# A change to a kernel

A Trainium2 kernel in raw Bass. Each change is traced through the code before it is run; then its result is given, and at the end why.

## The inputs

From the reference program:

~~~python
kernel_name = 'mk_lm_tower_d1_tok_ids512_r4_3669be'
~~~

The reference program's inputs, by name, type and shape:

~~~text
x: int32 [8, 512]
L0_tok_emb_weight: float32 [125, 128]
L0_tok_conv_weight: float32 [128, 1, 2]
L0_attn_init_states: float32 [4, 64]
L0_attn_A: float32 [64, 64]
L0_attn_B: float32 [128, 256]
L0_attn_C: float32 [256, 128]
L0_attn_D: float32 [128, 128]
L0_ffn_ln_g: float32 [128]
L0_ffn_ln_b: float32 [128]
L0_ffn_attn_w: float32 [128, 128]
L0_ffn_attn_b: float32 [128]
L0_ffn_gate_w: float32 [8, 128]
L0_ffn_fc1_w: float32 [8, 512, 128]
L0_ffn_fc1_b: float32 [8, 512]
L0_ffn_fc2_w: float32 [8, 128, 512]
L0_ffn_fc2_b: float32 [8, 128]
L0_ffn_next_w: float32 [128, 128]
L0_ffn_next_b: float32 [128]
~~~

## The kernel

This version passes the check below. Parts that the changes do not touch are left out, as marked.

~~~python
from contextlib import ExitStack
import concourse.bass as bass
import numpy as np
from concourse import mybir
ALU = mybir.AluOpType
ACT = mybir.ActivationFunctionType
AX = mybir.AxisListType
F32 = mybir.dt.float32
BF16 = mybir.dt.bfloat16
F32R = mybir.dt.float32r
I32 = mybir.dt.int32
P = 128
NB = 8
L = 512
T = 16
NCH = L // T
NG = 2
GB = NB // NG
VOC = 125
NH, DH = 4, 64
NP = NH * DH // P
CH = 128
NE, HID = 8, 512
HC = HID // P
TQ = P // NCH
NQ = T // TQ
EXT = T + 1
HALF = L // 2
QMAX = 127.0
EPS = 1e-5
ROUND = 12582912.0
E2 = float(np.exp(np.float32(2.0)))
NS = 2
LEVELS = NCH.bit_length() - 1
PA_COLS = dict(a=P, at=P, b=NP * P, init=NP, ln_g=1, ln_b=1, attn_b=1, next_b=1,
               fc1_b=NE * HC, fc2_b=NE)
PC_COLS = dict(ident=P, iota=1)
PB_COLS = dict(nw=CH, c=NP * CH, d=CH, attn=CH)
def spans(cols):
    out, at = {}, 0
    for name, n in cols.items():
        out[name] = slice(at, at + n)
        at += n
    return out, at
PA, PA_N = spans(PA_COLS)
PB, PB_N = spans(PB_COLS)
PC, PC_N = spans(PC_COLS)
def build(nc, ids, rows, emb, conv, pack_a, pack_b, pack_c, sel, fc1, fc2, out):
    with ExitStack() as ctx:
        def sb(name, shape, dt=F32):
            return ctx.enter_context(nc.sbuf_tensor(name, shape, dt))
        def sem(name):
            return ctx.enter_context(nc.semaphore(name))
        ids_i = sb("ids_i", [2 * NB, EXT * NCH // 2], I32)
        ids_b = sb("ids_b", [2 * NB, EXT * NCH // 2], BF16)
        rowsel = sb("rowsel", [2 * NB, 2 * NB, P], BF16)
        emb_w = sb("emb_w", [VOC, CH])
        conv_w = sb("conv_w", [P, 2 * CH])
        pa = sb("pa", [P, PA_N])
        pc = sb("pc", [P, PC_N])
        pb = sb("pb", [P, PB_N])
        sel_f = sb("sel_f", [NS * NQ * NH, NQ * NP * P])
        sel_r = sb("sel_r", [NS * NQ * NH, NQ * NP * P], F32R)
        fc1_w = sb("fc1_w", [P, NE * HID])
        fc2_w = sb("fc2_w", [P, NE * HID])
        out_w = sb("out_w", [P, NE, HC, CH])
        ones1 = sb("ones1", [1, P])
        neg_half = sb("neg_half", [P, 2 * NQ])
        inv_e = sb("inv_e", [P, 1])
# ... lines 70 to 73 left out
        scale_e = sb("scale_e", [P, 1])
        scale_c = sb("scale_c", [P, 1])
        scale_h = sb("scale_h", [P, 1])
        q_e = sb("q_e", [VOC, CH])
        q_c = sb("q_c", [P, 2 * CH])
        prod = sb("prod", [VOC, 2, CH])
        tab = sb("tab", [VOC, 2, 2, CH], BF16)
        onehot = sb("onehot", [VOC, 2, EXT * NCH], BF16)
        h = sb("h", [P, NB, NQ * CH])
        st1 = sb("st1", [P, 2, NQ, 6])
        mv1 = sb("mv1", [P, NB, NQ, 2])
        rstd1 = sb("rstd1", [P, NB, NQ])
        shift1 = sb("shift1", [P, NB, NQ])
        tmp1 = sb("tmp1", [P, 2, NQ])
        u = sb("u", [P, 2, NQ * CH])
        uT = sb("uT", [P, NB, T, NCH])
        pw = sb("pw", [P, T + 1, P])
        pw_t = sb("pw_t", [P, T.bit_length(), P])
        pk = sb("pk", [P, LEVELS, P])
        pk_t = sb("pk_t", [P, LEVELS, P])
        attn_g = sb("attn_g", [P, CH])
        attn_c = sb("attn_c", [P, 1])
        out_c = sb("out_c", [P, NE])
        X = sb("X", [P, NG, NP * GB, T, NCH])
        corr = sb("corr", [P, 2, NP * GB, NCH])
        E = sb("E", [P, NG, NP * GB, NCH])
        amax = sb("amax", [P, 2, NQ, NH])
        rcp = sb("rcp", [P, 2, NQ * NH])
        r_s = sb("r_s", [P, 2, NS, NQ * NH])
        r_T = sb("r_T", [NS * NQ * NH, 2, P], F32R)
        xh = sb("xh", [P, 2, NP, L])
        st2 = sb("st2", [P, 2, NQ, 6])
        mv2 = sb("mv2", [P, NB, NQ, 2])
        sq = sb("sq", [P, 2, 4, NQ])
        rstd2 = sb("rstd2", [P, NB, 2, NQ])
        xp = sb("xp", [P, 2, NQ * CH])
        xpT = sb("xpT", [P, 2, L])
        xa = sb("xa", [P, 2, NQ * CH])
        xaT = sb("xaT", [P, 2, 2, HALF])
        hid = sb("hid", [P, 2, HC, HALF])
        gel = sb("gel", [P, 2, L])
        res = sb("res", [P, 2, L])
        bank = [ctx.enter_context(nc.psum_tensor(f"bank{n}", [P, 512], F32)) for n in range(8)]
        bank_rt = bank[4][0:NS * NQ * NH, 0:P]
        ident = pc[:, PC["ident"]]
        ld_ids, ld_emb, ld_pa, ld_pb = sem("ld_ids"), sem("ld_emb"), sem("ld_pa"), sem("ld_pb")
        ld_pc, ld_sel, ld_fc1, ld_fc2 = sem("ld_pc"), sem("ld_sel"), sem("ld_fc1"), sem("ld_fc2")
        sel_ready, v2_ready, ld_conv = sem("sel_ready"), sem("v2_ready"), sem("ld_conv")
        pool_const = sem("pool_const")
        pool_link, dve_link = sem("pool_link"), sem("dve_link")
# ... lines 124 to 132 left out
        prep_done, prep_ready = sem("prep_done"), sem("prep_ready")
        step_done, x_ready = [sem(f"step_done{g}") for g in range(NG)], [sem(f"x_ready{g}") for g in range(NG)]
        fused_done, fused_ready, corr_ready = sem("fused_done"), sem("fused_ready"), sem("corr_ready")
# ... lines 136 to 139 left out
        rt_done, rT_ready, R_done, xh_ready = sem("rt_done"), sem("rT_ready"), sem("R_done"), sem("xh_ready")
# ... lines 141 to 143 left out
            sem("xp_t_done"), sem("xpT_ready"), sem("attn_done"), sem("xa_ready"))
        xa_t_done, xaT_ready = sem("xa_t_done"), sem("xaT_ready")
        fc1_done, hid_ready, o_done, gel_ready = sem("fc1_done"), sem("hid_ready"), sem("o_done"), sem("gel_ready")
        h2_t_done, res_ready = sem("h2_t_done"), sem("res_ready")
        stored = [sem("stored0"), sem("stored1")]
        def powers(n0, n1):
            return pw[:, n0:n1 + 1, :].rearrange("p n m -> p (n m)")
# ... lines 151 to 165 left out
            prev, prev_t = pk[:, lv, :], pk_t[:, lv, :]
        N_POW = len(prep)
        N_PREP = N_POW + 1
        def step_of(n):
            return pw[:, T, :] if n == 0 else pk[:, n, :]
        def ks_src(g, lv):
            return E[:, g, :, 0:NCH - 2 ** lv]
        def ks_dst(g, lv):
            return E[:, g, :, 2 ** lv:NCH]
        def ks_bank(g, lv):
            n = NP * GB * (NCH - 2 ** lv)
            return bank[(2, 3)[g]][:, 0:n].rearrange("p (a k) -> p a k", a=NP * GB)
        def x_step(g, i):
            return X[:, g, :, i, :]
        def expert(b, half):
            return (2 * b + half) % NE
        G0_FIRST = 6
        G0_ROUND = 3
        G0_FRONT = G0_ROUND * (NB + 2 - G0_FIRST)
        def embed_round_steps(b):
            return range(G0_ROUND * (b - G0_FIRST), G0_ROUND * (b - G0_FIRST + 1)) if b >= G0_FIRST else ()
        WITH_SECOND = T // 2
# ... lines 188 to 190 left out
        def group1_at(j, n):
            return group1_work[8 * (j + 3) + n]
        P2_BANKS = ((4, 5, 0, 1), (6, 7))
        def fused_at(j, n):
            slots = ((-3, 2), (-3, 4), (-3, 6), (-2, 0), (-2, 3), (-2, 6), (-1, 0), (-1, 3))
            return slots.index((j, n)) if (j, n) in slots else None
        def max_slot(j):
            return 0 if j == -3 else 4
        def second_bank(g, i):
            return bank[P2_BANKS[g][i % len(P2_BANKS[g])]][:, 0:NP * GB * NCH]
        assert len(group1_work) == 24
        with nc.Block() as block:
            @block.sync
            def _(sp):
                sp.dma_start(emb_w[:], emb).then_inc(ld_emb, 16)
                sp.dma_start(ids_i[:], ids).then_inc(ld_ids, 16)
                sp.dma_start(rowsel[:].rearrange("r j p -> r (j p)"), rows).then_inc(ld_ids, 16)
                sp.dma_start(pa[:], pack_a).then_inc(ld_pa, 16)
                sp.dma_start(pw[:, 1, :], pack_a[:, PA["a"]]).then_inc(ld_pa, 16)
                sp.dma_start(pb[:], pack_b).then_inc(ld_pb, 16)
                sp.dma_start(fc2_w[:].rearrange("p (e m) -> p e m", e=NE), fc2).then_inc(ld_fc2, 16)
                sp.dma_start(sel_f[:], sel).then_inc(ld_sel, 16)
                sp.dma_start(fc1_w[:], fc1).then_inc(ld_fc1, 16)
                for b in range(NB):
                    sp.wait_ge(res_ready, b + 1)
                    sp.dma_start(out[b], res[:, b % 2, :]).then_inc(stored[b % 2], 16)
                for s in range(2):
                    sp.wait_ge(stored[s], 16 * (NB // 2))
            @block.gpsimd
            def _(pool):
                nc.gpsimd.memset(ones1[:], 1.0).then_inc(pool_const, 1)
                nc.gpsimd.memset(neg_half[:], -0.5).then_inc(pool_const, 1)
                link = [0]
                def chained(ins):
                    link[0] += 1
                    ins.then_inc(pool_link, 1)
                    pool.wait_ge(pool_link, link[0])
                pool.wait_ge(pool_const, 2)
                pool.wait_ge(ld_pa, 32)
                for g in range(NG):
                    for a in range(NP):
                        nc.gpsimd.tensor_copy(E[:, g, a * GB:(a + 1) * GB, 0],
                                              pa[:, PA["init"]][:, a:a + 1].broadcast_to([P, GB])).then_inc(init_ready, 1)
                for b in range(NB):
                    pool.wait_ge(mv1_ready, b + 1)
                    r = rstd1[:, b, :]
                    chained(nc.gpsimd.tensor_scalar(tmp1[:, 0, :], mv1[:, b, :, 1], EPS, None, ALU.add))
                    chained(nc.gpsimd.tensor_tensor(r, tmp1[:, 0, :], neg_half[:, 0:NQ], ALU.pow))
                    chained(nc.gpsimd.tensor_tensor(tmp1[:, 1, :], mv1[:, b, :, 0], r, ALU.mult))
                    nc.gpsimd.tensor_scalar(shift1[:, b, :], tmp1[:, 1, :], -1.0, None, ALU.mult).then_inc(rstd1_ready, 1)
                pool.wait_ge(ld_sel, 16)
                nc.gpsimd.tensor_copy(sel_r[:], sel_f[:]).then_inc(sel_ready, 1)
                for j in range(-3, NB - 2):
                    for n in range(8):
                        if j < 0:
                            what, i = group1_at(j, n)
                            if what == "second":
                                pool.wait_ge(corr_ready, i + 1)
                                nc.gpsimd.tensor_tensor(x_step(1, i), x_step(1, i), corr[:, i % 2],
                                                        ALU.add).then_inc(x2_ready[1], 1)
                        b = j + 2
                        if n == 5 and b >= 0:
                            pool.wait_ge(v2_ready, b + 1)
                            nc.gpsimd.tensor_tensor(rstd2[:, b, :, :].rearrange("p s q -> p (s q)"),
                                                    sq[:, b % 2, 2:4, :].rearrange("p s q -> p (s q)"), neg_half[:],
                                                    ALU.pow).then_inc(rstd2_ready, 1)
            @block.scalar
            def _(act):
                act.dma_start(conv_w[:], conv[0:1, :].broadcast_to([P, 2 * CH])).then_inc(ld_conv, 16)
                act.dma_start(pc[:], pack_c).then_inc(ld_pc, 16)
                act.wait_ge(pool_const, 1)
                nc.scalar.activation(warm[:], ones1[0:1, 0:1], ACT.Gelu)
                def copy_out_prep(t):
                    act.wait_ge(prep_done, t + 1)
                    src = bank[4 + t % 2]
                    if t < N_POW:
                        dst = prep[t][0]
                        nc.scalar.activation(dst, src[:, 0:dst.shape[1]], ACT.Copy).then_inc(prep_ready, 1)
                    else:
                        nc.scalar.activation(attn_c[:], src[:, 0:1], ACT.Identity, bias=pa[:, PA["attn_b"]])
                        nc.scalar.activation(out_c[:], src[:, 1:1 + NE], ACT.Identity,
                                             bias=pa[:, PA["next_b"]]).then_inc(prep_ready, 1)
                def copy_step(g, i):
                    act.wait_ge(step_done[g], i + 1)
                    src = bank[6 + i % 2][:, 0:NP * GB * NCH].rearrange("p (a k) -> p a k", k=NCH)
                    nc.scalar.activation(x_step(g, i), src, ACT.Copy).then_inc(x_ready[g], 1)
                    if i == T - 1:
                        nc.scalar.activation(E[:, g, :, 1:NCH],
                                             src[:, :, 0:NCH - 1],
                                             ACT.Copy).then_inc(ends_ready[g], 1)
                copied = 0
                act.wait_ge(ld_pa, 32)
                for b in range(NB + 2):
# ... lines 284 to 295 left out
                    if 1 <= b <= NB:
# ... lines 297 to 299 left out
                        if b >= 3:
                            act.wait_ge(u_t_done, b - 2)
                        for q in range(NQ // 2, NQ):
                            s = slice(q * CH, (q + 1) * CH)
                            last = nc.scalar.activation(u[:, (b - 1) % 2, s], h[:, b - 1, s], ACT.Identity,
                                                        scale=rstd1[:, b - 1, q:q + 1], bias=shift1[:, b - 1, q:q + 1])
                        last.then_inc(u_act_ready, 1)
                    for i in embed_round_steps(b):
                        copy_step(0, i)
                for i in range(G0_FRONT, T):
                    copy_step(0, i)
                    for t in range(copied, min(copied + 2, N_PREP)):
                        copy_out_prep(t)
                        copied = t + 1
                for lv in range(LEVELS):
                    copy_step(1, lv)
                    if copied < N_PREP:
                        copy_out_prep(copied)
                        copied += 1
                for i in range(LEVELS, G1_LEFT):
                    copy_step(1, i)
                for j in range(-3, NB):
                    for n in range(8):
                        if j < 0:
# ... lines 324 to 326 left out
                            if what == "second":
                                act.wait_ge(p2_done[1], i + 1)
                                if i >= 2:
                                    act.wait_ge(x2_ready[1], i - 1)
                                nc.scalar.activation(corr[:, i % 2], second_bank(1, i).rearrange(
                                    "p (a k) -> p a k", k=NCH), ACT.Copy).then_inc(corr_ready, 1)
                            e = fused_at(j, n)
                            if e is not None:
                                act.wait_ge(fused_done, e + 1)
                                nc.scalar.activation(out_w[:, e, :, :].rearrange("p c o -> p (c o)"), bank[5][:],
                                                     ACT.Copy).then_inc(fused_ready, 1)
                        if j >= 0:
                            half, c = divmod(n, HC)
                            act.wait_ge(fc1_done, 8 * j + n + 1)
                            if j >= 1:
                                act.wait_ge(o_done, 2 * (j - 1) + half + 1)
                            e = expert(j, half)
                            nc.scalar.activation(hid[:, half, c, :], bank[5 + n % 2][:, 0:HALF], ACT.Gelu,
                                                 bias=pa[:, PA["fc1_b"]][:, e * HC + c:e * HC + c + 1]
                                                 ).then_inc(hid_ready, 1)
                        b = j + 1
                        if n == 0 and 0 <= b < NB:
                            act.wait_ge(xp_t_done, b + 1)
                            if b >= 2:
                                act.wait_ge(attn_done, b - 1)
                            nc.scalar.activation(xpT[:, b % 2, :], bank[3][:], ACT.Copy).then_inc(xpT_ready, 1)
                        if n == 7 and 0 <= b < NB:
                            act.wait_ge(xa_t_done, b + 1)
                            if b >= 2:
                                act.wait_ge(fc1_done, 8 * (b - 1))
                            nc.scalar.activation(
                                xaT[:, b % 2, :, :].rearrange("p s (i k) -> p s i k", i=T),
                                bank[3][:].rearrange("p (i s k) -> p s i k", i=T, s=2),
                                ACT.Identity, bias=attn_c[:]).then_inc(xaT_ready, 1)
                        b = j + 3
                        if n == 7 and b < NB:
                            act.wait_ge(rt_done, b + 1)
                            if b >= 2:
                                act.wait_ge(R_done, 2 * (b - 1))
                            nc.scalar.activation(r_T[:, b % 2, :], bank_rt, ACT.Copy).then_inc(rT_ready, 1)
                    if j >= 0:
# ... lines 368 to 377 left out
            def _(dve):
                link = [0]
                def chained(ins):
                    link[0] += 1
                    ins.then_inc(dve_link, 1)
                    dve.wait_ge(dve_link, link[0])
# ... lines 384 to 409 left out
                def one_hot(b):
                    for s in range(2):
                        n = 2 * b + s
                        dve.wait_ge(idb_done, n + 1)
                        if b >= 2:
                            dve.wait_ge(gat_done, b - 1)
                        w = EXT * NCH // 2
                        nc.vector.tensor_scalar(onehot[:, b % 2, s * w:(s + 1) * w], bank[n % 2][0:VOC, 0:w],
                                                pc[0:VOC, PC["iota"]], None, ALU.is_equal).then_inc(oh_ready, 1)
                def normalise(dst, src, b, mv, rstd):
                    for q in range(NQ):
                        s = slice(q * CH, (q + 1) * CH)
                        last = nc.vector.tensor_scalar(dst[:, b % 2, s], src[:, b, s], mv[:, b, q, 0:1],
                                                       rstd[:, b, 0, q:q + 1], ALU.subtract, ALU.mult)
                    return last
                def statistics(b, st, st_ready, mv, mv_ready):
                    for q in range(NQ):
                        last = nc.vector.bn_stats(st[:, b % 2, q, :], h[:, b, q * CH:(q + 1) * CH])
                    last.then_inc(st_ready, 1)
                    dve.wait_ge(st_ready, b + 1)
                    for q in range(NQ):
                        last = nc.vector.bn_aggr(mv[:, b, q, :], st[:, b % 2, q, :])
                    last.then_inc(mv_ready, 1)
# ... lines 433 to 454 left out
                def ks_add(g, lv):
                    dve.wait_ge(ks_done[g], lv + 1)
                    nc.vector.tensor_tensor(ks_dst(g, lv), ks_dst(g, lv), ks_bank(g, lv), ALU.add).then_inc(ks_ready[g], 1)
                def p2_add(i):
                    dve.wait_ge(p2_done[0], i + 1)
                    src = second_bank(0, i).rearrange("p (a k) -> p a k", k=NCH)
                    nc.vector.tensor_tensor(x_step(0, i), x_step(0, i), src, ALU.add).then_inc(x2_ready[0], 1)
                for lv in range(LEVELS):
                    ks_add(0, lv)
                for i in range(T):
                    p2_add(i)
                for j in range(-3, NB + 1):
                    for n in range(8):
                        if j < 0:
                            what, i = group1_at(j, n)
                            if what == "doubling":
                                ks_add(1, i)
                        b = j + 2
                        if n == 0 and 0 <= b < NB:
                            g, bb = divmod(b, GB)
                            for a in range(NP):
                                dve.wait_ge(R_done, 2 * b + a + 1)
                                if b >= 2:
                                    dve.wait_ge(y_done, b - 1)
# ... lines 479 to 538 left out
                            if b >= 2:
                                dve.wait_ge(xp_t_done, b - 1)
                            normalise(xp, h, b, mv2, rstd2).then_inc(xp_ready, 1)
            @block.tensor
            def _(pe):
                mm = nc.tensor.matmul
                def prepare(t):
                    if t >= 2:
                        pe.wait_ge(prep_ready, t - 1)
                    dst = bank[4 + t % 2]
                    if t < N_POW:
                        out_, lhs, rhs, need = prep[t]
                        if need > max(t - 1, 0):
                            pe.wait_ge(prep_ready, need)
                        last = mm(dst[:, 0:out_.shape[1]], lhs, rhs, start=True, stop=True)
                    else:
                        pe.wait_ge(ld_pb, 16)
                        mm(dst[:, 0:1], pb[:, PB["attn"]], pa[:, PA["ln_b"]], start=True, stop=True)
                        last = mm(dst[:, 1:1 + NE], pb[:, PB["nw"]], pa[:, PA["fc2_b"]], start=True, stop=True)
                    last.then_inc(prep_done, 1)
                def fuse(e):
                    pe.wait_ge(ld_fc2, 16)
                    if e == 0:
                        pe.wait_ge(x2_ready[0], T)
                    else:
                        pe.wait_ge(fused_ready, e)
                    for c in range(HC):
                        last = mm(bank[5][:, c * CH:(c + 1) * CH], fc2_w[:, e * HID + c * P:e * HID + (c + 1) * P],
                                  pb[:, PB["nw"]], start=True, stop=True)
                    last.then_inc(fused_done, 1)
                def spread_ids(b):
                    for s in range(2):
                        n = 2 * b + s
                        if n >= 2:
                            pe.wait_ge(oh_ready, n - 1)
                        mm(bank[n % 2][:, 0:EXT * NCH // 2], rowsel[:, n, :], ids_b[:], start=True,
                           stop=True).then_inc(idb_done, 1)
                def gather(b):
                    pe.wait_ge(oh_ready, 2 * b + 2)
                    if b >= 1:
                        pe.wait_ge(h_ready, b)
                    for q in range(NQ):
                        for n, (tap, part) in enumerate([(0, 0), (0, 1), (1, 0), (1, 1)]):
                            at = (q * TQ + tap) * NCH
                            last = mm(bank[2][:, q * CH:(q + 1) * CH], onehot[:, b % 2, at:at + P], tab[:, part, tap, :],
                                      start=(n == 0), stop=(n == 3))
                    last.then_inc(gat_done, 1)
                def transpose_u(b):
                    pe.wait_ge(u_ready, b + 1)
                    pe.wait_ge(u_act_ready, b + 1)
                    if b >= 1:
                        pe.wait_ge(uT_ready, b)
                    for q in range(NQ):
                        s = slice(q * CH, (q + 1) * CH)
                        last = nc.tensor.transpose(bank[3][:, s], u[:, b % 2, s], ident)
                    last.then_inc(u_t_done, 1)
                def scan_step(g, i):
                    dst = bank[6 + i % 2]
                    if i == 0:
                        pe.wait_ge(uT_ready, GB * (g + 1))
                    if g == 1 and i < 2:
                        pe.wait_ge(x_ready[0], T - 1 + i)
                    if i >= 2:
                        pe.wait_ge(x_ready[g], i - 1)
                    w = GB * NCH
                    for a in range(NP):
                        last = mm(dst[:, a * w:(a + 1) * w], pa[:, PA["b"]][:, a * P:(a + 1) * P], uT[:, g * GB:(g + 1) * GB, i, :],
                                  start=(a == 0), stop=(i == 0 and a == NP - 1))
                    if i >= 1:
                        pe.wait_ge(x_ready[g], i)
                        last = mm(dst[:, 0:NP * w], a1, x_step(g, i - 1), start=False, stop=True)
                    last.then_inc(step_done[g], 1)
                def ks_step(g, lv):
                    if lv == 0:
                        pe.wait_ge(init_ready, NG * NP)
                        pe.wait_ge(ends_ready[g], 1)
                        pe.wait_ge(prep_ready, N_POW)
                        pe.wait_ge(h_ready, NB)
                        pe.wait_ge(uT_ready, NB)
                    else:
                        pe.wait_ge(ks_ready[g], lv)
                    mm(ks_bank(g, lv), step_of(lv), ks_src(g, lv), start=True, stop=True).then_inc(ks_done[g], 1)
                def second_pass(g, i):
                    if i == 0:
                        pe.wait_ge(ks_ready[g], LEVELS)
                        pe.wait_ge(prep_ready, N_PREP)
                        pe.wait_ge(x_ready[g], T)
                    if i >= len(P2_BANKS[g]):
                        pe.wait_ge((x2_ready[0], corr_ready)[g], i + 1 - len(P2_BANKS[g]))
                    mm(second_bank(g, i), a1 if i == 0 else pw[:, i + 1, :],
                       E[:, g, :, :].rearrange("p a k -> p (a k)"), start=True, stop=True).then_inc(p2_done[g], 1)
                pe.wait_ge(ld_pc, 16)
                pe.wait_ge(amax_e_ready, 1)
                nc.tensor.transpose(bank[6][0:1, 0:VOC], amax_e[:], ident[0:VOC, 0:VOC]).then_inc(amax_t_done, 1)
                pe.wait_ge(pool_const, 2)
                pe.wait_ge(amax_row_ready, 1)
# ... lines 635 to 650 left out
                        prepared = t + 1
                    for i in embed_round_steps(b):
                        scan_step(0, i)
                for i in range(G0_FRONT, T):
                    scan_step(0, i)
                    for t in range(prepared, min(prepared + 2, N_PREP)):
                        prepare(t)
                        prepared = t + 1
                for lv in range(LEVELS):
                    ks_step(0, lv)
                    scan_step(1, lv)
                    if prepared < N_PREP:
                        prepare(prepared)
                        prepared += 1
                assert prepared == N_PREP
                for i in range(T):
                    second_pass(0, i)
                    if i % 2 == 0:
                        scan_step(1, LEVELS + i // 2)
                def transpose_x(b):
                    g, bb = divmod(b, GB)
                    pe.wait_ge(x2_ready[g], T)
                    for a in range(NP):
                        if b >= 1:
                            pe.wait_ge(xh_ready, 2 * (b - 1) + a + 1)
                        for q in range(NQ):
                            last = nc.tensor.transpose(bank[a][:, q * P:(q + 1) * P],
                                                       X[:, g, a * GB + bb, q * TQ:(q + 1) * TQ, :].rearrange("p i k -> p (i k)"),
                                                       ident)
                        last.then_inc(xt_done, 1)
                def transpose_r(b):
                    pe.wait_ge(rs_ready, b + 1)
                    if b == 0:
                        pe.wait_ge(x2_ready[0], T)
                    if b >= 4:
                        pe.wait_ge(res_ready, b - 3)
                    nc.tensor.transpose(bank_rt, r_s[:, b % 2, :, :].rearrange("p s n -> p (s n)"),
                                        ident).then_inc(rt_done, 1)
                def spread_r(b):
                    pe.wait_ge(rT_ready, b + 1)
                    pe.wait_ge(sel_ready, 1)
                    pe.wait_ge(amax_ready, b + 1)
                    for a in range(NP):
                        for q in range(NQ):
                            n = q * NP + a
                            last = mm(bank[a][:, q * P:(q + 1) * P], sel_r[:, n * P:(n + 1) * P], r_T[:, b % 2, :],
                                      start=True, stop=True)
                        last.then_inc(R_done, 1)
# ... lines 699 to 712 left out
                def transpose_xp(b):
                    pe.wait_ge(xp_ready, b + 1)
                    if b == 0:
                        pe.wait_ge(ks_ready[1], LEVELS)
                    else:
                        pe.wait_ge(xaT_ready, b)
                    for q in range(NQ):
                        s = slice(q * CH, (q + 1) * CH)
                        last = nc.tensor.transpose(bank[3][:, s], xp[:, b % 2, s], ident)
                    last.then_inc(xp_t_done, 1)
                def attn(b):
                    pe.wait_ge(attn_g_ready, 1)
                    pe.wait_ge(xpT_ready, b + 1)
                    pe.wait_ge(h2_ready, min(b + 2, NB))
                    for q in range(NQ):
                        s = slice(q * CH, (q + 1) * CH)
                        last = mm(bank[2][:, s], xpT[:, b % 2, s], attn_g[:], start=True, stop=True)
                    last.then_inc(attn_done, 1)
                def transpose_xa(b):
                    pe.wait_ge(xa_ready, b + 1)
                    for q in range(NQ):
                        s = slice(q * CH, (q + 1) * CH)
                        last = nc.tensor.transpose(bank[3][:, s], xa[:, b % 2, s], ident)
                    last.then_inc(xa_t_done, 1)
                def fc1_part(b, n):
                    half, c = divmod(n, HC)
                    e = expert(b, half)
                    if n == 0:
                        pe.wait_ge(xaT_ready, b + 1)
                        if b == 0:
                            pe.wait_ge(ld_fc1, 16)
                            pe.wait_ge(corr_ready, T)
                            pe.wait_ge(fused_ready, NE)
                    if 8 * b + n >= 2:
                        pe.wait_ge(hid_ready, 8 * b + n - 1)
                    mm(bank[5 + n % 2][:, 0:HALF], fc1_w[:, e * HID + c * P:e * HID + (c + 1) * P],
                       xaT[:, b % 2, half, :], start=True, stop=True).then_inc(fc1_done, 1)
                def out_part(b, n):
                    half, c = divmod(n, HC)
                    e = expert(b, half)
                    if n == 0 and b >= 1:
                        pe.wait_ge(gel_ready, b)
                    pe.wait_ge(hid_ready, 8 * b + n + 1)
                    last = mm(bank[7][:, half * HALF:(half + 1) * HALF], out_w[:, e, c, :], hid[:, half, c, :],
                              start=(c == 0), stop=(c == HC - 1))
                    if c == HC - 1:
                        last.then_inc(o_done, 1)
                def transpose_h(b):
                    pe.wait_ge(rT_ready, min(b + 4, NB))
                    if b >= 1:
                        pe.wait_ge(res_ready, b)
                    for q in range(NQ):
                        s = slice(q * CH, (q + 1) * CH)
                        last = nc.tensor.transpose(bank[4][:, s], h[:, b, s], ident)
                    last.then_inc(h2_t_done, 1)
# ... lines 768 to 798 left out
def kernel(x, L0_tok_emb_weight, L0_tok_conv_weight, L0_attn_init_states, L0_attn_A, L0_attn_B, L0_attn_C,
# ... lines 800 to 806 left out
    before = np.full((NB, 1, NCH), -1, ids.dtype)
    before[:, 0, 1:] = ids[:, T - 1, :-1]
    ids = np.concatenate([before, ids], 1).reshape(2 * NB, EXT * NCH // 2)
    def diag(a):
        out = np.zeros((P, P), a.dtype)
        out[:DH, :DH] = a
        out[DH:, DH:] = a
        return out
    A = f(L0_attn_A)
# ... lines 816 to 819 left out
        fc1_b=f(L0_ffn_fc1_b).reshape(NE * HC, P).T, fc2_b=f(L0_ffn_fc2_b).T)
# ... lines 821 to 837 left out
    args = {n: nc.dram_tensor(f"in_{n}", a.shape, mybir.dt.from_np(a.dtype), kind="ExternalInput").ap()
            for n, a in arrays.items()}
    out = nc.dram_tensor("out", (NB, P, L), F32, kind="ExternalOutput").ap()
# ... lines 841 to 845 left out
~~~

## The check

Each version is built for the chip and then run in the instruction-level simulator with its race detector on. The run must end, and the outputs must be finite and agree with the reference within bounds. A version can fail by a data race, a semaphore race, a deadlock, NaN or inf, wrong values, a read of memory that it has not written, or a refusal by the build. The simulator fills memory that was never written with NaN and refuses most reads of bytes that still belong to an earlier tile.

## Change 1, to the kernel above

~~~diff
--- before.py
+++ after.py
@@ -51,19 +51,26 @@
             return ctx.enter_context(nc.sbuf_tensor(name, shape, dt))
         def sem(name):
             return ctx.enter_context(nc.semaphore(name))
-        ids_i = sb("ids_i", [2 * NB, EXT * NCH // 2], I32)
-        ids_b = sb("ids_b", [2 * NB, EXT * NCH // 2], BF16)
-        rowsel = sb("rowsel", [2 * NB, 2 * NB, P], BF16)
-        emb_w = sb("emb_w", [VOC, CH])
-        conv_w = sb("conv_w", [P, 2 * CH])
         pa = sb("pa", [P, PA_N])
         pc = sb("pc", [P, PC_N])
         pb = sb("pb", [P, PB_N])
-        sel_f = sb("sel_f", [NS * NQ * NH, NQ * NP * P])
         sel_r = sb("sel_r", [NS * NQ * NH, NQ * NP * P], F32R)
-        fc1_w = sb("fc1_w", [P, NE * HID])
-        fc2_w = sb("fc2_w", [P, NE * HID])
-        out_w = sb("out_w", [P, NE, HC, CH])
+        fc1_p = [sb(f"fc1_p{s}", [P, NE * HID], F32R) for s in range(NS)]
+        out_hi = sb("out_hi", [P, NE, HC * CH], F32R)
+        with ExitStack() as embedding:
+            def sb_embedding(name, shape, dt=F32):
+                return embedding.enter_context(nc.sbuf_tensor(name, shape, dt))
+            emb_w = sb_embedding("emb_w", [VOC, CH])
+            conv_w = sb_embedding("conv_w", [P, 2 * CH])
+            q_e = sb_embedding("q_e", [VOC, CH])
+            q_c = sb_embedding("q_c", [P, 2 * CH])
+            prod = sb_embedding("prod", [VOC, 2, CH])
+            tab = sb_embedding("tab", [VOC, 2, 2, CH], BF16)
+            onehot = sb_embedding("onehot", [VOC, 2, EXT * NCH], BF16)
+            st1 = sb_embedding("st1", [P, 2, NQ, 6])
+            tmp1 = sb_embedding("tmp1", [P, 2, NQ])
+            u = sb_embedding("u", [P, 2, NQ * CH])
+        out_p = [out_hi, sb("out_lo", [P, NE, HC * CH], F32R)]
         ones1 = sb("ones1", [1, P])
         neg_half = sb("neg_half", [P, 2 * NQ])
         inv_e = sb("inv_e", [P, 1])
@@ -74,23 +81,21 @@
         scale_e = sb("scale_e", [P, 1])
         scale_c = sb("scale_c", [P, 1])
         scale_h = sb("scale_h", [P, 1])
-        q_e = sb("q_e", [VOC, CH])
-        q_c = sb("q_c", [P, 2 * CH])
-        prod = sb("prod", [VOC, 2, CH])
-        tab = sb("tab", [VOC, 2, 2, CH], BF16)
-        onehot = sb("onehot", [VOC, 2, EXT * NCH], BF16)
         h = sb("h", [P, NB, NQ * CH])
-        st1 = sb("st1", [P, 2, NQ, 6])
         mv1 = sb("mv1", [P, NB, NQ, 2])
         rstd1 = sb("rstd1", [P, NB, NQ])
         shift1 = sb("shift1", [P, NB, NQ])
-        tmp1 = sb("tmp1", [P, 2, NQ])
-        u = sb("u", [P, 2, NQ * CH])
         uT = sb("uT", [P, NB, T, NCH])
-        pw = sb("pw", [P, T + 1, P])
-        pw_t = sb("pw_t", [P, T.bit_length(), P])
-        pk = sb("pk", [P, LEVELS, P])
-        pk_t = sb("pk_t", [P, LEVELS, P])
+        with ExitStack() as scan_only:
+            def sb_scan(name, shape):
+                return scan_only.enter_context(nc.sbuf_tensor(name, shape, F32))
+            pw = sb_scan("pw", [P, T + 1, P])
+            pw_t = sb_scan("pw_t", [P, T.bit_length(), P])
+            pk = sb_scan("pk", [P, LEVELS, P])
+            pk_t = sb_scan("pk_t", [P, LEVELS, P])
+        gel = sb("gel", [P, 2, L])
+        res = sb("res", [P, 2, L])
+        sb("gap", [P, (T + 1 + T.bit_length() + 2 * LEVELS) * P - 4 * L])
         attn_g = sb("attn_g", [P, CH])
         attn_c = sb("attn_c", [P, 1])
         out_c = sb("out_c", [P, NE])
@@ -101,18 +106,26 @@
         rcp = sb("rcp", [P, 2, NQ * NH])
         r_s = sb("r_s", [P, 2, NS, NQ * NH])
         r_T = sb("r_T", [NS * NQ * NH, 2, P], F32R)
-        xh = sb("xh", [P, 2, NP, L])
         st2 = sb("st2", [P, 2, NQ, 6])
         mv2 = sb("mv2", [P, NB, NQ, 2])
         sq = sb("sq", [P, 2, 4, NQ])
         rstd2 = sb("rstd2", [P, NB, 2, NQ])
+        with ExitStack() as early:
+            def sb_early(name, shape, dt=F32):
+                return early.enter_context(nc.sbuf_tensor(name, shape, dt))
+            fc2_w = sb_early("fc2_w", [P, NE * HID])
+            fc1_w = sb_early("fc1_w", [P, NE * HID])
+            ids_i = sb_early("ids_i", [2 * NB, EXT * NCH // 2], I32)
+            ids_b = sb_early("ids_b", [2 * NB, EXT * NCH // 2], BF16)
+            rowsel = sb_early("rowsel", [2 * NB, 2 * NB, P], BF16)
+            sel_f = sb_early("sel_f", [NS * NQ * NH, NQ * NP * P])
+        hid_p = [sb(f"hid_p{s}", [P, 2, HC, HALF], F32R) for s in range(NS)]
+        hid_f = sb("hid_f", [P, 2, HALF])
+        xh = sb("xh", [P, 2, NP, L])
         xp = sb("xp", [P, 2, NQ * CH])
         xpT = sb("xpT", [P, 2, L])
         xa = sb("xa", [P, 2, NQ * CH])
-        xaT = sb("xaT", [P, 2, 2, HALF])
-        hid = sb("hid", [P, 2, HC, HALF])
-        gel = sb("gel", [P, 2, L])
-        res = sb("res", [P, 2, L])
+        xaT_p = [sb(f"xaT_p{s}", [P, 2, 2, HALF], F32R) for s in range(NS)]
         bank = [ctx.enter_context(nc.psum_tensor(f"bank{n}", [P, 512], F32)) for n in range(8)]
         bank_rt = bank[4][0:NS * NQ * NH, 0:P]
         ident = pc[:, PC["ident"]]
@@ -144,6 +157,8 @@
             sem("xp_t_done"), sem("xpT_ready"), sem("attn_done"), sem("xa_ready"))
         xa_t_done, xaT_ready = sem("xa_t_done"), sem("xaT_ready")
         fc1_done, hid_ready, o_done, gel_ready = sem("fc1_done"), sem("hid_ready"), sem("o_done"), sem("gel_ready")
+        fc1_split, fused_lo_ready, xaT_lo_ready, hid_lo_ready = (
+            sem("fc1_split"), sem("fused_lo_ready"), sem("xaT_lo_ready"), sem("hid_lo_ready"))
         h2_t_done, res_ready = sem("h2_t_done"), sem("res_ready")
         stored = [sem("stored0"), sem("stored1")]
         def powers(n0, n1):
@@ -166,6 +181,7 @@
             prev, prev_t = pk[:, lv, :], pk_t[:, lv, :]
         N_POW = len(prep)
         N_PREP = N_POW + 1
+        PARTS = ((0, 0), (1, 0), (0, 1))
         def step_of(n):
             return pw[:, T, :] if n == 0 else pk[:, n, :]
         def ks_src(g, lv):
@@ -192,8 +208,8 @@
             return group1_work[8 * (j + 3) + n]
         P2_BANKS = ((4, 5, 0, 1), (6, 7))
         def fused_at(j, n):
-            slots = ((-3, 2), (-3, 4), (-3, 6), (-2, 0), (-2, 3), (-2, 6), (-1, 0), (-1, 3))
-            return slots.index((j, n)) if (j, n) in slots else None
+            slots = ((-3, 2), (-3, 5), (-2, 3), (-1, 0))
+            return NE - len(slots) + slots.index((j, n)) if (j, n) in slots else None
         def max_slot(j):
             return 0 if j == -3 else 4
         def second_bank(g, i):
@@ -240,8 +256,23 @@
                     nc.gpsimd.tensor_scalar(shift1[:, b, :], tmp1[:, 1, :], -1.0, None, ALU.mult).then_inc(rstd1_ready, 1)
                 pool.wait_ge(ld_sel, 16)
                 nc.gpsimd.tensor_copy(sel_r[:], sel_f[:]).then_inc(sel_ready, 1)
-                for j in range(-3, NB - 2):
+                for e in range(NE):
+                    if e == 0:
+                        pool.wait_ge(ld_fc1, 16)
+                    s = slice(e * HID, (e + 1) * HID)
+                    chained(nc.gpsimd.tensor_copy(fc1_p[0][:, s], fc1_w[:, s]))
+                    nc.gpsimd.tensor_tensor(fc1_p[1][:, s], fc1_w[:, s], fc1_p[0][:, s].bitcast(F32),
+                                            ALU.subtract).then_inc(fc1_split, 1)
+                for j in range(-3, NB):
                     for n in range(8):
+                        if j >= 0:
+                            m, (half, c) = 8 * j + n, divmod(n, HC)
+                            pool.wait_ge(hid_ready, m + 1)
+                            if j >= 1:
+                                pool.wait_ge(o_done, 2 * (j - 1) + half + 1)
+                            nc.gpsimd.tensor_tensor(hid_p[1][:, half, c, :], hid_f[:, m % 2, :],
+                                                    hid_p[0][:, half, c, :].bitcast(F32),
+                                                    ALU.subtract).then_inc(hid_lo_ready, 1)
                         if j < 0:
                             what, i = group1_at(j, n)
                             if what == "second":
@@ -249,7 +280,7 @@
                                 nc.gpsimd.tensor_tensor(x_step(1, i), x_step(1, i), corr[:, i % 2],
                                                         ALU.add).then_inc(x2_ready[1], 1)
                         b = j + 2
-                        if n == 5 and b >= 0:
+                        if n == 5 and 0 <= b < NB:
                             pool.wait_ge(v2_ready, b + 1)
                             nc.gpsimd.tensor_tensor(rstd2[:, b, :, :].rearrange("p s q -> p (s q)"),
                                                     sq[:, b % 2, 2:4, :].rearrange("p s q -> p (s q)"), neg_half[:],
@@ -270,6 +301,9 @@
                         nc.scalar.activation(attn_c[:], src[:, 0:1], ACT.Identity, bias=pa[:, PA["attn_b"]])
                         nc.scalar.activation(out_c[:], src[:, 1:1 + NE], ACT.Identity,
                                              bias=pa[:, PA["next_b"]]).then_inc(prep_ready, 1)
+                def copy_fused(e):
+                    act.wait_ge(fused_done, e + 1)
+                    nc.scalar.activation(out_p[0][:, e, :], bank[5][:], ACT.Copy).then_inc(fused_ready, 1)
                 def copy_step(g, i):
                     act.wait_ge(step_done[g], i + 1)
                     src = bank[6 + i % 2][:, 0:NP * GB * NCH].rearrange("p (a k) -> p a k", k=NCH)
@@ -306,16 +340,13 @@
                         last.then_inc(u_act_ready, 1)
                     for i in embed_round_steps(b):
                         copy_step(0, i)
+                for t in range(copied, N_PREP):
+                    copy_out_prep(t)
                 for i in range(G0_FRONT, T):
                     copy_step(0, i)
-                    for t in range(copied, min(copied + 2, N_PREP)):
-                        copy_out_prep(t)
-                        copied = t + 1
+                    copy_fused(i - G0_FRONT)
                 for lv in range(LEVELS):
                     copy_step(1, lv)
-                    if copied < N_PREP:
-                        copy_out_prep(copied)
-                        copied += 1
                 for i in range(LEVELS, G1_LEFT):
                     copy_step(1, i)
                 for j in range(-3, NB):
@@ -332,18 +363,20 @@
                                     "p (a k) -> p a k", k=NCH), ACT.Copy).then_inc(corr_ready, 1)
                             e = fused_at(j, n)
                             if e is not None:
-                                act.wait_ge(fused_done, e + 1)
-                                nc.scalar.activation(out_w[:, e, :, :].rearrange("p c o -> p (c o)"), bank[5][:],
-                                                     ACT.Copy).then_inc(fused_ready, 1)
+                                copy_fused(e)
                         if j >= 0:
-                            half, c = divmod(n, HC)
-                            act.wait_ge(fc1_done, 8 * j + n + 1)
+                            m, (half, c) = 8 * j + n, divmod(n, HC)
+                            act.wait_ge(fc1_done, m + 1)
+                            if m >= 2:
+                                act.wait_ge(hid_lo_ready, m - 1)
                             if j >= 1:
                                 act.wait_ge(o_done, 2 * (j - 1) + half + 1)
                             e = expert(j, half)
-                            nc.scalar.activation(hid[:, half, c, :], bank[5 + n % 2][:, 0:HALF], ACT.Gelu,
-                                                 bias=pa[:, PA["fc1_b"]][:, e * HC + c:e * HC + c + 1]
-                                                 ).then_inc(hid_ready, 1)
+                            bias = pa[:, PA["fc1_b"]][:, e * HC + c:e * HC + c + 1]
+                            src = bank[5 + n % 2][:, 0:HALF]
+                            nc.scalar.activation(hid_f[:, m % 2, :], src, ACT.Gelu, bias=bias)
+                            nc.scalar.activation(hid_p[0][:, half, c, :], src, ACT.Gelu,
+                                                 bias=bias).then_inc(hid_ready, 1)
                         b = j + 1
                         if n == 0 and 0 <= b < NB:
                             act.wait_ge(xp_t_done, b + 1)
@@ -355,7 +388,7 @@
                             if b >= 2:
                                 act.wait_ge(fc1_done, 8 * (b - 1))
                             nc.scalar.activation(
-                                xaT[:, b % 2, :, :].rearrange("p s (i k) -> p s i k", i=T),
+                                xaT_p[0][:, b % 2, :, :].rearrange("p s (i k) -> p s i k", i=T),
                                 bank[3][:].rearrange("p (i s k) -> p s i k", i=T, s=2),
                                 ACT.Identity, bias=attn_c[:]).then_inc(xaT_ready, 1)
                         b = j + 3
@@ -459,6 +492,12 @@
                     dve.wait_ge(p2_done[0], i + 1)
                     src = second_bank(0, i).rearrange("p (a k) -> p a k", k=NCH)
                     nc.vector.tensor_tensor(x_step(0, i), x_step(0, i), src, ALU.add).then_inc(x2_ready[0], 1)
+                def fused_lo(e):
+                    dve.wait_ge(fused_ready, e + 1)
+                    nc.vector.tensor_tensor(out_p[1][:, e, :], bank[5][:], out_p[0][:, e, :].bitcast(F32),
+                                            ALU.subtract).then_inc(fused_lo_ready, 1)
+                for i in range(G0_FRONT, T):
+                    fused_lo(i - G0_FRONT)
                 for lv in range(LEVELS):
                     ks_add(0, lv)
                 for i in range(T):
@@ -469,6 +508,9 @@
                             what, i = group1_at(j, n)
                             if what == "doubling":
                                 ks_add(1, i)
+                            e = fused_at(j, n)
+                            if e is not None:
+                                fused_lo(e)
                         b = j + 2
                         if n == 0 and 0 <= b < NB:
                             g, bb = divmod(b, GB)
@@ -539,6 +581,20 @@
                             if b >= 2:
                                 dve.wait_ge(xp_t_done, b - 1)
                             normalise(xp, h, b, mv2, rstd2).then_inc(xp_ready, 1)
+                        b = j + 1
+                        if n == 7 and 0 <= b < NB:
+                            dve.wait_ge(xaT_ready, b + 1)
+                            if b >= 2:
+                                dve.wait_ge(fc1_done, 8 * (b - 1))
+                            for half in range(2):
+                                view = "p (i k) -> p i k"
+                                last = nc.vector.scalar_tensor_tensor(
+                                    out=xaT_p[1][:, b % 2, half, :].rearrange(view, i=T),
+                                    in0=bank[3][:].rearrange("p (i s k) -> p s i k", i=T, s=2)[:, half],
+                                    scalar=attn_c[:],
+                                    in1=xaT_p[0][:, b % 2, half, :].bitcast(F32).rearrange(view, i=T),
+                                    op0=ALU.add, op1=ALU.subtract)
+                            last.then_inc(xaT_lo_ready, 1)
             @block.tensor
             def _(pe):
                 mm = nc.tensor.matmul
@@ -559,9 +615,11 @@
                 def fuse(e):
                     pe.wait_ge(ld_fc2, 16)
                     if e == 0:
+                        pe.wait_ge(prep_ready, N_PREP)
+                    else:
+                        pe.wait_ge(fused_lo_ready, e)
+                    if e == T - G0_FRONT:
                         pe.wait_ge(x2_ready[0], T)
-                    else:
-                        pe.wait_ge(fused_ready, e)
                     for c in range(HC):
                         last = mm(bank[5][:, c * CH:(c + 1) * CH], fc2_w[:, e * HID + c * P:e * HID + (c + 1) * P],
                                   pb[:, PB["nw"]], start=True, stop=True)
@@ -622,6 +680,7 @@
                     if i == 0:
                         pe.wait_ge(ks_ready[g], LEVELS)
                         pe.wait_ge(prep_ready, N_PREP)
+                        pe.wait_ge(fused_lo_ready, T - G0_FRONT)
                         pe.wait_ge(x_ready[g], T)
                     if i >= len(P2_BANKS[g]):
                         pe.wait_ge((x2_ready[0], corr_ready)[g], i + 1 - len(P2_BANKS[g]))
@@ -651,18 +710,14 @@
                         prepared = t + 1
                     for i in embed_round_steps(b):
                         scan_step(0, i)
+                for t in range(prepared, N_PREP):
+                    prepare(t)
                 for i in range(G0_FRONT, T):
                     scan_step(0, i)
-                    for t in range(prepared, min(prepared + 2, N_PREP)):
-                        prepare(t)
-                        prepared = t + 1
+                    fuse(i - G0_FRONT)
                 for lv in range(LEVELS):
                     ks_step(0, lv)
                     scan_step(1, lv)
-                    if prepared < N_PREP:
-                        prepare(prepared)
-                        prepared += 1
-                assert prepared == N_PREP
                 for i in range(T):
                     second_pass(0, i)
                     if i % 2 == 0:
@@ -715,7 +770,7 @@
                     if b == 0:
                         pe.wait_ge(ks_ready[1], LEVELS)
                     else:
-                        pe.wait_ge(xaT_ready, b)
+                        pe.wait_ge(xaT_lo_ready, b)
                     for q in range(NQ):
                         s = slice(q * CH, (q + 1) * CH)
                         last = nc.tensor.transpose(bank[3][:, s], xp[:, b % 2, s], ident)
@@ -740,21 +795,29 @@
                     if n == 0:
                         pe.wait_ge(xaT_ready, b + 1)
                         if b == 0:
-                            pe.wait_ge(ld_fc1, 16)
+                            pe.wait_ge(fc1_split, NE)
                             pe.wait_ge(corr_ready, T)
-                            pe.wait_ge(fused_ready, NE)
+                            pe.wait_ge(fused_lo_ready, NE)
                     if 8 * b + n >= 2:
                         pe.wait_ge(hid_ready, 8 * b + n - 1)
-                    mm(bank[5 + n % 2][:, 0:HALF], fc1_w[:, e * HID + c * P:e * HID + (c + 1) * P],
-                       xaT[:, b % 2, half, :], start=True, stop=True).then_inc(fc1_done, 1)
+                    for k, (w, m) in enumerate(PARTS):
+                        if n == 0 and m == 1:
+                            pe.wait_ge(xaT_lo_ready, b + 1)
+                        last = mm(bank[5 + n % 2][:, 0:HALF], fc1_p[w][:, e * HID + c * P:e * HID + (c + 1) * P],
+                                  xaT_p[m][:, b % 2, half, :], start=(k == 0), stop=(k == len(PARTS) - 1))
+                    last.then_inc(fc1_done, 1)
                 def out_part(b, n):
                     half, c = divmod(n, HC)
                     e = expert(b, half)
                     if n == 0 and b >= 1:
                         pe.wait_ge(gel_ready, b)
                     pe.wait_ge(hid_ready, 8 * b + n + 1)
-                    last = mm(bank[7][:, half * HALF:(half + 1) * HALF], out_w[:, e, c, :], hid[:, half, c, :],
-                              start=(c == 0), stop=(c == HC - 1))
+                    for k, (w, m) in enumerate(PARTS):
+                        if m == 1:
+                            pe.wait_ge(hid_lo_ready, 8 * b + n + 1)
+                        last = mm(bank[7][:, half * HALF:(half + 1) * HALF], out_p[w][:, e, c * CH:(c + 1) * CH],
+                                  hid_p[m][:, half, c, :], start=(c == 0 and k == 0),
+                                  stop=(c == HC - 1 and k == len(PARTS) - 1))
                     if c == HC - 1:
                         last.then_inc(o_done, 1)
                 def transpose_h(b):
~~~

### Trace

1. Hunks in order.
- SBUF: `embedding`, `scan_only` and `early` stacks close before their memory is reused. `out_lo` follows `embedding`; `gel`, `res`, `gap` follow `scan_only`; `hid_p`, `hid_f`, `xh`, `xp`, `xpT`, `xa`, `xaT_p` follow `early`.
- Four semaphores: `fc1_split`, `fused_lo_ready`, `xaT_lo_ready`, `hid_lo_ready`. `PARTS` gives three matmul products.
- `fused_at` keeps four slots, for e = 4..7.
- Pool: splits `fc1_w` into `fc1_p`, and makes `hid_p[1]`; its loop runs to NB.
- ACT: `copy_fused`, preparation copies moved earlier, Gelu twice, `xaT_p[0]`.
- DVE: `fused_lo` on bank 5, `xaT_p[1]` from bank 3.
- PE: `fuse` moved earlier, waits on the low parts, three matmuls in `fc1_part` and `out_part`.

2. `embedding`. TQ = 4 and NQ = 4. Bytes per partition: 512+1024+512+1024+1024+1024+2176+192+32+4096 = 11616. `out_lo` takes 16384 from the same start. Could `fused_lo(0..3)` overwrite `u` or `onehot` while they are live? PE issues fuse(0) after the embedding rounds, matmuls complete in program order, and DVE waits `fused_ready`, which ACT raises after its own `u` writes. `tmp1` is finished before `rstd1_ready`, after which ACT's normalisation depends on `shift1`. The exact ACT wait sits in left-out lines. The printed chain shows nothing loose.

3. `scan_only`. `pw` is 17·512 = 8704 B, `pw_t` 5·512 = 2560, `pk` and `pk_t` 2560 each: 16384. `gel` 4096 + `res` 4096 + `gap` (32·128 − 2048)·4 = 8192 gives 16384 too. `gel` sits on `pw[0..7]`, `res` on `pw[8..15]`. The last reader is `second_pass(1, 15)`; `fc1_part(0, 0)` waits `corr_ready` 16, and output comes after `o_done`. Closed by `pe.wait_ge(corr_ready, T)`.

4. `early`. With `fc2_w` at offset 0: `fc2_w` 0..16384, `fc1_w` 16384..32768, `ids_i` to 33856, `ids_b` to 34400, `rowsel` to 38496, `sel_f` to 42592. New occupants: `hid_p[0]` and `hid_p[1]`, 8192 each, cover `fc2_w`. `hid_f` (2048) covers 16384..18432, `xh` (8192) 18432..26624, `xp` to 30720, `xpT` to 34816, `xa` to 38912, `xaT_p` to 47104.
So `hid_f` and `xh` share bytes with `fc1_w`: expert e of `fc1_w` occupies 2048 B at 16384 + 2048e, so `xh[:, 0]` (4096 B) covers experts 1 and 2, `xh[:, 1]` experts 3 and 4, and `xp` experts 5 and 6.

5. Is each of these new writers ordered behind the last reader of the old bytes? `hid_p`: ACT writes after `fc1_done`, and `fc1_part` waits `fused_lo_ready` NE, so all `fuse` reads are over. `hid_f`: ACT waits `fc1_done` 1, and PE's first part waits `pe.wait_ge(fc1_split, NE)`. Both close. `xaT_p` on `sel_f`: `sel_ready` precedes `spread_r`, and xa comes after it.

6. `xh`. The readers of `fc1_w` are Pool's `tensor_copy(fc1_p[0][:, s], fc1_w[:, s])` and the subtract, issued after `sel_ready`. The low-part increment is `fc1_split`; its only waiter is PE in `fc1_part` at b = 0. DVE works on block b = j + 2 at n == 0: for b = 0 this is j = −2, where it waits `R_done` 1 and 2 and, by `xh_ready` and the name, produces `xh`; the writing line is in left-out lines, but they are unchanged and cannot name the new `fc1_split`.
What stands behind `R_done`? `spread_r(0)` waits `rT_ready` 1, `sel_ready` 1 and `amax_ready` 1. `sel_ready` is raised before the split begins. `rT_ready` comes from ACT at j = −3, n = 7, after `rt_done`, which rests on `rs_ready` and `x2_ready[0]`, both DVE work.

7. Can another Pool increment after the split carry the order? There are `x2_ready[1]`, `rstd2_ready`, `hid_lo_ready` and the private `pool_link`.
- `rstd2_ready`: first raised at j = −2, n = 5 after `v2_ready` 1, which DVE raises for block 0; those statistics follow the block's attention output, not precede `xh`.
- `x2_ready[1]`: raised only after `corr_ready`, that is after `second_pass(1, 0)`, which needs `ks_ready[1]` 5 and `x_ready[1]` 16. PE's scans of group 1 before the loop reach LEVELS + 7 = 12, leaving 3 steps, and then 5 doublings: 8 of the 24 slots, filling j = −3. Second steps therefore begin at j = −2, and ACT first waits `x2_ready[1]` at i = 2. ACT's copy of `r_T` for block 0 is at j = −3, before it.
So no chain leads from Pool's reads of experts 1 and 2 to DVE's first `xh` write. The `ld_fc1` DMA write is in the same position, since only Pool waits for it.

8. Is the gap merely unlikely in time? The split is 16 short Pool instructions, and DVE reaches `xh` after a long scan, so values would probably survive. The order nonetheless rests on durations alone; the Trainium skill's architecture page says engines run in parallel and synchronise only through semaphores. A race detector looks for exactly this missing edge.

9. `xp`, `xpT` and `xa`: `normalise(xp, ...)` uses `rstd2`, whose Pool increment is behind the split in Pool's stream, so these are much better ordered. This makes `xh` the one exposed buffer.

10. PSUM. Bank 5: `fuse(e)` waits `fused_lo_ready` e, so both ACT and DVE are done; `second_pass(0, 0)` waits 4 before using banks 4, 5, 0, 1; `fuse(4)` waits `x2_ready[0]` 16. `prepare` ends before `fuse(0)` by `prep_ready` N_PREP. Bank 3: DVE reads after `xaT_ready`, and the next `transpose_xp` waits `xaT_lo_ready`. No collision between engines: DVE follows ACT in each case.

11. Slots and cycles. `hid_f[:, m % 2]` is rewritten after `hid_lo_ready` m − 1, that is after part m − 2. `hid_p[1]` waits `o_done` of the prior round. Pool at j, n = 5 needs `hid_ready` 8j + 6 and then serves `rstd2` of block j + 2, needed later. No cycle shows. The start and stop flags over `PARTS` open once per group; the group halves of bank 7 run one after the other, so the clearing of bits by the second does no harm.

12. Operands: Pool touches only SBUF, and each DVE subtract has one PSUM tensor input. All legal on the printed lines.

13. Forecast: banks, split arithmetic and counts hold. The fault is `xh` laid over `fc1_w` while only PE waits `fc1_split`; DVE's first `xh` write and Pool's reads of experts 1 and 2 are unordered on every schedule. The expected failure is a data race in SBUF.

Verdict before the run: it fails with a data race (chance of passing: 23 in 100).

### Result

The version failed with a data race.

~~~text
RaceCondition: Single-core race (core 0)
WRITE(xh) without proper synchronization with prior op READ(fc1_w) which is Pool instruction #48, but this WRITE is only synchronized with Pool instructions through #44.
Prior Instruction I-161 :  PL TensorTensor wait:S[pool_link]>=26 out=[dt.float32r@fc1_p1_set+512:[[4096, 128], [1, 512]]] in=[dt.float32@fc1_w_set+512:[[4096, 128], [1, 512]], dt.float32@fc1_p0_set+512:[[4096, 128], [1, 512]]] op=AluOpType.subtract  update:S[fc1_split]++1
Current Instruction I-1322 : DVE TensorTensor wait:S[R_done]>=1 out=[dt.float32@xh_set:[[2048, 128], [1, 512]]] in=[dt.float32@X_set:[[8192, 128], [1, 512]], dt.float32@bank0_set:[[512, 128], [1, 512]]] op=AluOpType.mult  update:S[xh_ready]++1
~~~

## Trying a fix

Step 6 found it: the message pairs Pool's #48, expert 1's subtract raising `fc1_split`, with DVE's write of `xh` after `R_done` 1, ordered only through Pool #44. DVE itself needs `fc1_split` at `NE` before block 0; `xh` covers experts 1 to 4.

~~~diff
--- before.py
+++ after.py
@@ -515,4 +515,6 @@
                         if n == 0 and 0 <= b < NB:
                             g, bb = divmod(b, GB)
+                            if b == 0:
+                                dve.wait_ge(fc1_split, NE)
                             for a in range(NP):
                                 dve.wait_ge(R_done, 2 * b + a + 1)
~~~

Eight increments of `fc1_split` cover every Pool read of `fc1_w`, and Pool's wait on `ld_fc1` orders the DMA write too. Later `xp`, `xpT` and `xa` follow DVE's wait. The split needs only loads and earlier `mv1_ready` work, so no cycle appears. The remaining risk is a second fault hidden behind this race, in the later Pool loop, the low parts or a left-out line; the printed counts agree, so a pass is likely. Chance of passing: 85 in 100.

The patched version passed the check.

The run confirms that eight counts of `fc1_split` ahead of DVE's first `xh` write remove the race and that no second fault or deadlock showed; the patched version was not run on a chip. The patch cures the fault. Its wait is wider than `xh` needs: `xh` lies on experts 1 to 4, so five counts would cover it, and the wait for `NE` also holds it behind experts 5 to 7.

## Why change 1 failed

The rule, from the race message and the Trainium skill's architecture page, is that engines are ordered only by semaphores, so where a tensor is laid over another and the engines differ, an edge is needed from the last reads and writes of the old bytes to the first write of the new tensor on them. In the first kernel `fc1_w` and `xh` were separate live tensors, and no such edge was needed.

A chip is exposed as well: a late Pool would split `xh` values as weights. Whether timing does that is not run.

The trace in hindsight. Step 6 decided it, on step 4's setting of the bytes of `xh` against `fc1_w`, by finding PE the only waiter on `fc1_split`; step 7 then ruled out the other Pool increments. Both hold.

Step 2 rests on left-out ACT waits, step 6 on the left-out `xh` write, which the message prints, and step 7 partly on the left-out `group1_work` order and `v2_ready` lines. Step 8's surviving values are a guess, not run. The patched version settles, for the check, the doubt of step 2. It does not settle step 9, since the new DVE wait also orders `xp` behind the split.

To carry over. When tensors are laid over the bytes of one that closed earlier, compute which new tensor covers each old byte range and follow the order, by semaphores where the engines differ, from the last reads and writes of the old bytes, DMA writes included, to the first write there, on every engine that writes. A wait on another engine, placed later, does not order that write.
